# A change to a kernel

A Trainium2 kernel in raw Bass. Each change is traced through the code before it is run; then its result is given, and at the end why.

## The inputs

From the reference program:

~~~python
kernel_name = 'mk_recurrent_d1_jaxref_r8_442af5'
~~~

The reference program's inputs, by name, type and shape:

~~~text
L0_attn_x: float32 [2, 1024, 512]
L0_attn_Wq: float32 [512, 512]
L0_attn_Wkv: float32 [512, 256]
L0_attn_Wo: float32 [512, 512]
L0_attn_bo: float32 [512]
L0_ffn_gate_w: float32 [1376, 512]
L0_ffn_up_w: float32 [1376, 512]
L0_ffn_down_w: float32 [512, 1376]
L0_ffn_gate_a: float32 [16, 512]
L0_ffn_gate_b: float32 [1376, 16]
L0_ffn_up_a: float32 [16, 512]
L0_ffn_up_b: float32 [1376, 16]
L0_ffn_down_a: float32 [16, 1376]
L0_ffn_down_b: float32 [512, 16]
~~~

## The kernel

This version passes the check below. Parts that the changes do not touch are left out, as marked.

~~~python
from contextlib import ExitStack
from itertools import accumulate
import concourse.bass as bass
from concourse import mybir
F32 = mybir.dt.float32
F32R = mybir.dt.float32r
BF16 = mybir.dt.bfloat16
ACT = mybir.ActivationFunctionType
ALU = mybir.AluOpType
AX = mybir.AxisListType
P = 128
C = 512
LOWEST = -3.0e38
DMA = 16
B, T, D, F, R = 2, 1024, 512, 1376, 16
H, G = 32, 8
HD, REP = D // H, H // G
TOK = B * T
KT = D // P
NCH, TT = TOK // C, C // P
NT = TOK // P
NH = -(-F // P)
rows = [min(P, F - P * h) for h in range(NH)]
FULL = F // P
NBLK = H * HD // P + 1
N = B * G
QT = T // P
ROWS = 3 * HD
AUG = ROWS + 2
HALF_ROWS = P // 2
BESIDE_ROWS, LR = 32, 96
BT_COLS = [512, 512, F - 1024]
JOBS = [
# ... lines 34 to 37 left out
NJ = len(JOBS)
JOB_COLS = [max(col + q1 - q0 for _, q0, q1, col in job) for job in JOBS]
HALF = [0, 0, 0, 1, 1, 1, 1, 1, 1, 1]
HALF_END = {2: 0, 9: 1}
DIAGONAL = [[col for kt, q0, _, col in job if P * kt == q0] for job in JOBS]
MASKED = [j for j in range(NJ) if DIAGONAL[j]]
SLOTS = NJ * REP
TOGETHER = {0: [0], 2: [1, 2], 4: [3, 4], 6: [5, 6], 8: [7, 8], 9: [9]}
UNITS = [[(qt, 0, P * (qt + 1), 0, True) for qt in range(4)], []]
for _qt in range(4, QT):
    UNITS[1] += [(_qt, 0, 512, 0, False), (_qt, 512, P * (_qt - 3), 1, True)]
UNIT = [(2 * pair + odd, a, spec) for a in range(2) for pair in range(REP // 2) for spec in UNITS[a] for odd in range(2)]
NU = len(UNIT)
NU_A = REP * len(UNITS[0])
S_BANKS, ST_BANKS = 3, 2
STREAM = []
for _g in range(N):
    for _w in range(NU):
        STREAM.append(("unit", NU * _g + _w))
        if _w == NU_A + 1:
            STREAM.append(("turn", 2 * _g))
        if _w == 1 and _g:
            STREAM.append(("turn", 2 * _g - 1))
STREAM.append(("turn", 2 * N - 1))
POSITION = {entry: p for p, entry in enumerate(STREAM)}
LOAD, LOAD_V = 1, 19
FIRST_UNIT, UNIT_SLOTS = 6, 39
CONTEXT = 2
COPY_O = [15, 3]
STORE_O = [16, 4]
LOAD_SUMS = [24, 10]
INVERT = [29, 14]
STORE_INV = [31, 16]
LAST_SLOTS = 18
KEYS_BLOCK = NBLK - 1
LEADING = [(c, blk) for c in range(2) for blk in (KEYS_BLOCK, 0)]
BESIDE = {2: (0, 1), 3: (1, 1)}
AFTER = [(0, 2), (1, 2), (0, 3), (1, 3)] + [(c, blk) for blk in range(NBLK - 1) for c in (2, 3)]
PROJECTED = LEADING + [p for c in BESIDE for p in (BESIDE[c], (c, KEYS_BLOCK))] + AFTER
RAW_LOW, RAW_DOWN = 2 * NH, 2 * NH + 4
RAWS = RAW_DOWN + NH
STEPS = dict(turn=1, proj=KT, value=TT, fold=2, hidden=2 * KT, down_fold=2, down=NH, out=KT)
FIRST_HIDDEN = 6
SOON = 1
LOAD_AT, NORMALISE_AT, ROUND_AT, LOWER_AT = 5, 2, 4, 6
WO_STEPS = 2
def context_beside(t):
    if t >= NT - 2:
        return NT // 2 + t - (NT - 2)
    return t - 1 if 1 <= t <= NT // 2 else None
def bank_order():
    for c in range(2):
        for k in range(KT):
            yield "turn", c, k
    for c, blk in LEADING:
        yield "proj", c, blk
    for c in range(2):
        yield "value", c, 0
    for c in BESIDE:
        for k in range(KT):
            yield "turn", c, k
        yield ("proj", *BESIDE[c])
        yield "proj", c, KEYS_BLOCK
        yield "value", c, 0
    for i in range(2):
        yield "fold", 0, i
    for c, blk in AFTER[:SOON]:
        yield "proj", c, blk
    for h in range(NH):
        for c in range(NCH):
            yield "hidden", h, c
            if c == 1:
                if h + 1 < NH:
                    for i in range(2):
                        yield "fold", h + 1, i
                yield "proj", *AFTER[SOON + h]
    for h in range(NH):
        yield "down_fold", h, 0
    for t in range(NT):
        yield "down", t, 0
        if 1 <= t <= NT // 2:
            yield "out", t - 1, 0
    for t in range(NT // 2, NT):
        yield "out", t, 0
KEYS = list(bank_order())
NUMBER = {key: u for u, key in enumerate(KEYS)}
NUMBER_STEPS = dict(zip(KEYS, accumulate(STEPS[kind] for kind, *_ in KEYS)))
TOTAL = sum(STEPS[kind] for kind, *_ in NUMBER)
LEAD = sum(STEPS[kind] for (kind, *_), u in NUMBER.items() if u <= NUMBER["proj", 1, 0])
EARLY = NUMBER_STEPS[("proj", *AFTER[SOON - 1])] - FIRST_HIDDEN - LEAD
MIDDLE = SLOTS * N
TAIL = TOTAL - LEAD - EARLY - MIDDLE
def bank_places():
    last, turn, places, prior = [None] * 8, 0, {}, {}
    for u, (kind, a, b) in enumerate(KEYS):
        if kind == "hidden":
            used = (0, 1)
        elif u < 8:
            used = (u,)
        else:
            used, turn = (turn,), 1 - turn
        places[kind, a, b] = used
        prior[kind, a, b] = sorted({last[n] for n in used} - {None})
        for n in used:
            last[n] = u
    return places, prior
BANKS, PRIOR = bank_places()
def interleave(attention, background, background_first=False):
    done = 0
    while done < LEAD:
        done += next(background)
    if not background_first:
        next(attention)
    for slot in range(SLOTS * (N + 1) + LAST_SLOTS):
        if slot < SLOTS:
            due = LEAD - -EARLY * (slot + 1) // SLOTS
        elif slot < SLOTS * (N + 1):
            due = LEAD + EARLY + MIDDLE * (slot + 1 - SLOTS) // (SLOTS * N)
        else:
            due = LEAD + EARLY + MIDDLE + slot + 1 - SLOTS * (N + 1)
        while done < due:
            done += next(background)
        next(attention, None)
    for _ in background:
        pass
def rounds():
    for i in range(-1, N + 1):
        for n in range(SLOTS if i < N else LAST_SLOTS):
            yield i, n
def stream_slots():
    weight = [150 + spec[2] for _, _, spec in UNIT]
    slots, slot = [], -1
    for kind, n in STREAM:
        if kind == "unit" and n % 2 == 0:
            g, w = divmod(n, NU)
            even = SLOTS * g + FIRST_UNIT + UNIT_SLOTS * sum(weight[:w]) // sum(weight)
            even -= even % 2
            slot = even if even > slot else even + 1
        slots.append(slot)
    return slots
STREAM_SLOT = stream_slots()
def entries_due(i, n):
    return [p for p, slot in enumerate(STREAM_SLOT) if slot == SLOTS * (i + 1) + n]
def matmul_hi_lo(pe, out, lhs_hi, lhs_lo, rhs_hi, rhs_lo, start, stop):
    pe.matmul(out, lhs_hi, rhs_hi, start=start, stop=False)
    pe.matmul(out, lhs_hi, rhs_lo, start=False, stop=False)
    return pe.matmul(out, lhs_lo, rhs_hi, start=False, stop=stop)
def layer(nc, x, Wq, Wkv, Wo, bo, gate_w, up_w, down_w, low_a, low_b, low_a_down, low_b_down, out):
# ... lines 186 to 189 left out
    s = {n: nc.dram_tensor(f"scratch_{n}", shape, F32).ap() for n, shape in scratch.items()}
    with ExitStack() as ctx:
        def sbuf(stack, name, shape, dt=F32):
            return stack.enter_context(nc.sbuf_tensor(name, shape, dt))
        def in_place(stack, name, shape, part):
            with ExitStack() as brief:
                whole = sbuf(brief, name, shape)
            return whole, sbuf(stack, name + part, shape, F32R)
        def sem(name):
            return ctx.enter_context(nc.semaphore(name))
# ... lines 200 to 216 left out
        a_d, bT_d = bT[:, 0], bT[:, 1, 0:D]
        with ExitStack() as first:
            xh = sbuf(first, "x_hi", [P, NCH, KT, C], F32R)
            xl = sbuf(first, "x_lo", [P, NCH, KT, C], F32R)
            wqh = sbuf(first, "wq_hi", [P, KT, H * HD], F32R)
            wq, wql = in_place(first, "wq", [P, KT, H * HD], "_lo")
            ph = sbuf(first, "proj_hi", [P, 2, C], F32R)
            pl = sbuf(first, "proj_lo", [P, 2, C], F32R)
            with ExitStack() as own:
                xT = sbuf(own, "xT", [P, 2, KT, C])
# ... lines 227 to 259 left out
        def psum(name):
            return ctx.enter_context(nc.psum_tensor(name, [P, C], F32))
# ... lines 262 to 283 left out
        xn_ready = sem("xn_ready")
# ... lines 285 to 287 left out
        xT_lo_late = sem("xT_lo_late")
# ... lines 289 to 291 left out
        v_copied = sem("v_copied")
        v_stored = [sem(f"v_stored{i}") for i in range(2)]
# ... lines 294 to 299 left out
        w_hi = sem("w_hi_done")
        w_lo = sem("w_lo_done")
# ... lines 302 to 352 left out
        def bank_of(key):
            return (*bank, *sb_, *st, ob)[BANKS[key][0]]
        def wait_filled(engine, key):
            engine.wait_ge(filled, NUMBER[key] + 1)
        def raw_tile(n):
            return ring[:, n % 8].rearrange("p (k h) -> p k h", k=KT)[:, :, 0:rows[n // 2]]
        def folded(key):
            return bank_of(key)[:, :].rearrange("p (k h) -> p k h", k=KT)[:, :, 0:rows[key[1]]]
        def projection(c, blk):
            return PROJECTED.index((c, blk))
        def read_out(kind, a, b):
            if kind == "hidden":
                return (gate_read, NCH * a + b + 1), (up_read, NCH * a + b + 1)
            return dict(turn=(xT_copied, KT * a + b + 1), proj=(p_lo, (kind == "proj" and projection(a, b)) + 1), value=(v_copied, a + 1),
                        fold=(w_sum, 2 * a + b + 1), down_fold=(d_sum, a + 1), down=(y_done, a + 1),
                        out=(r1_done, a + 1))[kind],
        def low_down_piece(n):
            src = low_b_down if n == 3 else low_a_down[:, 512 * n:512 * n + BT_COLS[n]]
            return ring[0:LR, (RAW_LOW + n) % 8, 0:src.shape[-1]], src
        def low_down_split(n):
            return bT_d if n == 3 else a_d[:, 512 * n:512 * n + BT_COLS[n]]
        def projected(n):
            if 2 <= n < 4:
                return leading_hi[n - 2], leading_lo[n - 2]
            return ph[:, n % 2], pl[:, n % 2]
        def head_rows(h, n):
            return slice(64 * (h % 2), 64 * (h % 2) + n)
        block = ctx.enter_context(nc.Block())
        @block.gpsimd
        def _(pool):
# ... lines 383 to 397 left out
            def attention():
                for i, n in rounds():
                    j, h = divmod(n, REP)
                    if 0 <= i < N and h == REP - 1 and DIAGONAL[j]:
                        job = NJ * i + j
                        pool.wait_ge(exp_done, REP * (job + 1))
                        for col in DIAGONAL[j]:
                            blk = prob[:, job % 3, :, col:col + P]
                            ins = pool.affine_select(out=blk, in_=blk, compare_op=ALU.is_ge, fill=0.0, base=0,
                                                     pattern=[[0, REP], [1, P]], channel_multiplier=-1)
                        ins.then_inc(masked, 1)
                    yield
            def finish(h, c):
                hp, n = rows[h], NCH * h + c
                pool.wait_ge(gate_read, n + 1)
                pool.wait_ge(up_read, n + 1)
                pool.tensor_tensor(th[0:hp, n % 2], th[0:hp, n % 2], hid[0:hp, n % 2], ALU.mult).then_inc(tanh_used, 1)
                pool.wait_ge(tanh_used, n + 1)
                pool.tensor_tensor(hid[0:hp, n % 2], th[0:hp, n % 2], hid[0:hp, n % 2], ALU.add).then_inc(hid_done, 1)
            def low_weight(h, i):
                n = 2 * h + i
                pool.wait_ge(w_hi, n + 1)
                pool.tensor_tensor(wl[:, h % 2, i, :, 0:rows[h]], raw_tile(n), wh[:, h % 2, i, :, 0:rows[h]],
                                   ALU.subtract).then_inc(w_lo, 1)
            def low_down(h):
                hp = rows[h]
                pool.wait_ge(d_hi, h + 1)
                if h == NH - 1:
                    pool.wait_ge(d_lo, h)
                pool.tensor_tensor(dl[0:hp, h], ring[0:hp, (RAW_DOWN + h) % 8], dh[0:hp, h], ALU.subtract).then_inc(d_lo, 1)
            def low_hidden(h, c):
                hp, n = rows[h], NCH * h + c
                pool.wait_ge(hid_hi, n + 1)
                pool.wait_ge(hid_done, n + 1)
                pool.tensor_tensor(hid_l[0:hp, n % 2], hid[0:hp, n % 2], hid_h[0:hp, n % 2], ALU.subtract)\
                    .then_inc(hid_lo, 1)
            def low_context(t):
                pool.wait_ge(ch_done, t + 1)
                pool.tensor_tensor(cl[:, t % 3], cr[:, t % 3], ch[:, t % 3], ALU.subtract).then_inc(cl_done, 1)
            def low_x(c, kt):
                pool.wait_ge(xT_copied, KT * c + kt + 1)
                pool.tensor_tensor(xl[:, c, kt], xT[:, c % 2, kt], xh[:, c, kt], ALU.subtract).then_inc(xT_lo_late, 1)
            def low_query_weights(blk):
                cols = slice(blk * P, (blk + 1) * P)
                pool.wait_ge(wq_hi, blk + 1)
                pool.tensor_tensor(wql[:, :, cols], wq[:, :, cols], wqh[:, :, cols], ALU.subtract).then_inc(wq_lo, 1)
# ... lines 444 to 484 left out
                def add(t):
                    pool.wait_ge(x_again[t % 6], DMA * (t // 6 + 1))
                    pool.wait_ge(r2_done, t + 1)
                    pool.tensor_tensor(ring[:, t % 8], ring[:, t % 8], xt[:, t % 6], ALU.add).then_inc(r3_done, 1)
# ... lines 489 to 503 left out
        def _(sp):
            def load_x(c):
                if c >= 2:
                    wait_filled(sp, ("turn", c - 2, KT - 1))
                sp.dma_start(x_in[:, c % 2], x_rows[c]).then_inc(x_landed[c % 2], DMA)
            def load_first():
                for a in range(2):
                    sp.wait_ge(p_stored[a], 3 * DMA)
                sp.wait_ge(zero_stored, DMA * (B + 2))
                for h in range(2):
                    sp.dma_start(k[head_rows(h, ROWS), 0, 0:C].bitcast(F32), k_dram[0][:, 0:C]).then_inc(first_loaded[0], DMA)
                for h in range(REP):
                    sp.dma_start(q[head_rows(h, AUG), 0, h // 2, 0:C].bitcast(F32), q_dram[h][:, 0:C])\
                        .then_inc(first_loaded[h // 2], DMA)
            def store_projection(c, blk):
                n = projection(c, blk)
                b, t0 = divmod(c * C, T)
                sp.wait_ge(p_lo, n + 1)
                hi, lo = (tile.bitcast(F32) for tile in projected(n))
                if blk < KEYS_BLOCK:
                    dst = s["q"][b, blk * (P // HD):(blk + 1) * (P // HD), 0:ROWS, t0:t0 + C]\
                        .rearrange("h (j e) t -> h j e t", j=3)
                    parts = (hi, hi, lo)
                else:
                    dst = s["k"][:, b, :, :, t0:t0 + C]
                    parts = (hi, lo, hi)
                for j, part_ in enumerate(parts):
                    sp.dma_start(dst[:, j], part_).then_inc(p_stored[n % 2], DMA)
            def store_value(c):
                b, t0 = divmod(c * C, T)
                sp.wait_ge(v_copied, c + 1)
                sp.dma_start(s["v"][:, b].rearrange("g p t e -> p g t e")[:, :, t0 // P:t0 // P + TT],
                             vs[:, c % 2]).then_inc(v_stored[c % 2], DMA)
            def load_raw(n):
                if n in (0, 4):
                    wait_filled(sp, ("turn", 2 + n // 4, KT - 1))
                before = n - 8
                if before >= RAW_DOWN:
                    sp.wait_ge(d_lo, before - RAW_DOWN + 1)
                elif before >= RAW_LOW:
                    sp.wait_ge(low_lo, 2 + before - RAW_LOW + 1)
                elif before >= 0:
                    sp.wait_ge(w_lo, before + 1)
                if n < RAW_LOW:
                    h, i = divmod(n, 2)
                    dst, src = raw_tile(n), raw_weights[i][h, :, :, 0:rows[h]]
                elif n < RAW_DOWN:
                    dst, src = low_down_piece(n - RAW_LOW)
                else:
                    h = n - RAW_DOWN
                    dst, src = ring[0:rows[h], n % 8], down_w[h * P:h * P + rows[h]]
                sp.dma_start(dst, src).then_inc(raw_landed[n % 8], DMA)
            def load_more_raw(n):
                if n + 8 < RAWS:
                    load_raw(n + 8)
            def store_hidden(n):
                h, c = divmod(n, NCH)
                sp.wait_ge(hid_lo, n + 1)
                for j, part_ in enumerate((hid_h, hid_l)):
                    sp.dma_start(s["hid"][j, h, 0:rows[h], c * C:(c + 1) * C], part_[0:rows[h], n % 2].bitcast(F32))\
                        .then_inc(hid_stored[n % 2], DMA)
            def load_hidden(t):
                if t >= 2:
                    wait_filled(sp, ("down", t - 2, 0))
                else:
                    sp.wait_ge(zero_stored, (B + 2) * DMA)
                    for i in range(2):
                        sp.wait_ge(hid_stored[i], 2 * DMA * NH * NCH // 2)
                sp.dma_start(hin[:, t % 2].rearrange("p j h n -> p (j h) n").bitcast(F32),
                             s["hid"][:, :, :, t * P:(t + 1) * P].rearrange("j h p n -> p (j h) n"))\
                    .then_inc(hin_landed[t % 2], DMA)
            def load_out(t):
# ... lines 576 to 578 left out
                else:
                    wait_filled(sp, ("hidden", NH - 1, NCH - 1))
                if t % TT == 0:
                    sp.wait_ge(o_stored[a], DMA * (b + 1) * G)
# ... lines 583 to 587 left out
            def load_again(t):
                if t >= 6:
                    sp.wait_ge(r3_done, t - 5)
                sp.dma_start(xt[:, t % 6], x_tiles[t]).then_inc(x_again[t % 6], DMA)
            def store_out(t):
                sp.wait_ge(r3_done, t + 1)
                sp.dma_start(out_tiles[t], ring[:, t % 8]).then_inc(out_stored[t % 8], DMA)
            def background():
                for c in range(2):
                    yield KT * STEPS["turn"]
                    load_x(2 + c)
                for c, blk in LEADING:
                    yield STEPS["proj"]
                    store_projection(c, blk)
                    if (c, blk) == (0, 0):
                        load_first()
                for c in range(2):
                    yield STEPS["value"]
                    store_value(c)
                for c in BESIDE:
                    yield KT * STEPS["turn"]
                    for n in range(4 * (c - 2), 4 * (c - 2) + 4):
                        load_raw(n)
                    yield STEPS["proj"]
                    store_projection(*BESIDE[c])
                    yield STEPS["proj"]
                    store_projection(c, KEYS_BLOCK)
                    yield STEPS["value"]
                    store_value(c)
                yield 2 * STEPS["fold"]
                for c, blk in AFTER[:SOON]:
                    yield STEPS["proj"]
                    store_projection(c, blk)
                for h in range(NH):
                    for c in range(NCH):
                        yield STEPS["hidden"]
                        if h or c:
                            store_hidden(NCH * h + c - 1)
                        if h == NH - 1:
                            load_more_raw(RAW_LOW + c)
                        if h == 0 and c == 0 or h + 1 < NH and c == 2:
                            for i in range(2):
                                load_more_raw(2 * (h + c // 2) + i)
# ... lines 631 to 633 left out
                for h in range(NH):
# ... lines 635 to 641 left out
                    if h == 3:
                        store_hidden(NCH * NH - 1)
                    if h == 5:
                        load_hidden(0)
# ... lines 646 to 672 left out
            def attention():
                for i, n in rounds():
                    if n == LOAD and i + 1 < N:
# ... lines 676 to 683 left out
                        else:
                            sp.wait_ge(st_done, SLOTS * (g - 1))
                        cols = slice(0, T) if g else slice(C, T)
                        for h in range(2):
# ... lines 688 to 692 left out
                    if n == LOAD_V and i + 1 < N:
                        g = i + 1
                        for a in range(2):
                            sp.wait_ge(v_stored[a], DMA * (g % 2 + 1))
                        if g >= 3:
                            sp.wait_ge(pv_done, NJ * (g - 2))
# ... lines 699 to 751 left out
        def _(pe):
            def take_bank(key):
                for u in PRIOR[key]:
                    for read in read_out(*KEYS[u]):
                        pe.wait_ge(*read)
                return bank_of(key)
            def turn_x(c, kt):
                pe.wait_ge(xn_ready, c + 1)
                out_ = take_bank(("turn", c, kt))
                for t in range(TT):
                    mm = pe.transpose(out_[:, t * P:(t + 1) * P], x_in[:, c % 2, t, kt * P:(kt + 1) * P], ident[:, :])
                mm.then_inc(filled, 1)
                yield STEPS["turn"]
            def project(c, blk):
                if c < 2:
                    pe.wait_ge(xT_lo, KT * (c + 1))
                else:
                    pe.wait_ge(xT_lo_late, KT * (c - 1))
                if blk < KEYS_BLOCK:
                    pe.wait_ge(wq_lo, blk + 1)
                else:
                    pe.wait_ge(wk_lo, 1)
                out_ = take_bank(("proj", c, blk))
                for kt in range(KT):
                    if blk < KEYS_BLOCK:
                        lh, ll = (w[:, kt, blk * P:(blk + 1) * P] for w in (wqh, wql))
                    else:
                        lh, ll = (w[:, kt].rearrange("p g e -> p (g e)") for w in (wkh, wkl))
                    mm = matmul_hi_lo(pe, out_[:, :], lh, ll, xh[:, c, kt], xl[:, c, kt], kt == 0, kt == KT - 1)
                    if kt == KT - 1:
                        mm.then_inc(filled, 1)
                    yield 1
            def value(c):
                pe.wait_ge(xT_copied, KT * (c + 1))
                out_ = take_bank(("value", c, 0))
                for t in range(TT):
                    for kt in range(KT):
                        mm = pe.matmul(out_[:, t * P:(t + 1) * P], xT[:, c % 2, kt, t * P:(t + 1) * P],
                                       wkv[:, kt, :, 1], start=kt == 0, stop=kt == KT - 1)
                    if t == TT - 1:
                        mm.then_inc(filled, 1)
                    yield 1
            def fold(h, i):
                hp = rows[h]
                pe.wait_ge(low_lo, 2)
                out_ = take_bank(("fold", h, i))
                for kt in range(KT):
                    mm = pe.matmul(out_[:, kt * P:kt * P + hp], a_gu[:, i, kt * P:(kt + 1) * P],
                                   bT[:, i, h * P:h * P + hp], start=True, stop=True)
                    if kt == KT - 1:
                        mm.then_inc(filled, 1)
                    if kt % 2:
                        yield 1
            def hidden(h, c):
# ... lines 806 to 809 left out
                for cross in range(2):
                    if cross:
                        pe.wait_ge(crossed, NCH * h + c + 1)
                    for kt in range(KT):
                        for w_, x_ in ((wh, xh), (wl, xh), (wh, xl)):
                            for odd in range(2):
                                i = odd ^ cross
                                half = head_rows(odd, HALF_ROWS)
                                mm = pe.matmul(bank[i][0:hp, :], w_[half, h % 2, i, kt, 0:hp], x_[half, c, kt],
                                               start=not cross and kt == 0 and w_ is wh and x_ is xh,
                                               stop=cross == 1 and kt == KT - 1 and x_ is xl)
                        if kt == KT - 1:
                            mm.then_inc(filled if cross else crossed, 1)
                        yield 1
            def fold_down(h):
                hp = rows[h]
                pe.wait_ge(low_lo, 6)
                out_ = take_bank(("down_fold", h, 0))
                pe.matmul(out_[0:hp, :], a_d[:, h * P:h * P + hp], bT_d[:, :], start=True, stop=True).then_inc(filled, 1)
                yield STEPS["down_fold"]
            def down(t):
                pe.wait_ge(hin_landed[t % 2], DMA * (t // 2 + 1))
                out_ = take_bank(("down", t, 0))
                for h in range(NH):
                    hp = rows[h]
                    if t == 0:
                        pe.wait_ge(d_lo, h + 1)
                    mm = matmul_hi_lo(pe, out_[:, :], hin[0:hp, t % 2, 0, h], hin[0:hp, t % 2, 1, h], dh[0:hp, h], dl[0:hp, h],
                                      h == 0, h == NH - 1)
                    if h == NH - 1:
                        mm.then_inc(filled, 1)
                    yield 1
            def output(t):
                pe.wait_ge(wo_lo, KT)
                pe.wait_ge(cl_done, t + 1)
                out_ = take_bank(("out", t, 0))
                for kb in range(KT):
                    mm = matmul_hi_lo(pe, out_[:, :], ch[:, t % 3, kb], cl[:, t % 3, kb], woh[:, kb], wol[:, kb],
                                      kb == 0, kb == KT - 1)
                    if kb == KT - 1:
                        mm.then_inc(filled, 1)
                    yield 1
            def background():
                pe.wait_ge(id_made, 2)
                for c in range(2):
                    for kt in range(KT):
                        yield from turn_x(c, kt)
                for c, blk in LEADING:
                    yield from project(c, blk)
                for c in range(2):
                    yield from value(c)
                for c in BESIDE:
                    for kt in range(KT):
                        yield from turn_x(c, kt)
                    yield from project(*BESIDE[c])
                    yield from project(c, KEYS_BLOCK)
                    yield from value(c)
                for i in range(2):
                    yield from fold(0, i)
                for c, blk in AFTER[:SOON]:
                    yield from project(c, blk)
                for h in range(NH):
                    for c in range(NCH):
                        yield from hidden(h, c)
                        if c == 1:
                            if h + 1 < NH:
                                for i in range(2):
                                    yield from fold(h + 1, i)
                            yield from project(*AFTER[SOON + h])
                for h in range(NH):
                    yield from fold_down(h)
                for t in range(NT):
                    yield from down(t)
                    if 1 <= t <= NT // 2:
                        yield from output(t - 1)
                for t in range(NT // 2, NT):
                    yield from output(t)
            def wait_score_bank(p):
                if p >= S_BANKS:
                    kind, n = STREAM[p - S_BANKS]
                    pe.wait_ge(s_read if kind == "unit" else m_copied, n + 1)
            def score_pair(n):
                g, w = divmod(n, NU)
                h, a, (qt, k0, wd, _, _) = UNIT[w]
                if g == 0 and a == 0 and w % (NU_A // 2) == 0:
                    pe.wait_ge(first_loaded[h // 2], (2 if h else 4) * DMA)
                elif w % (NU_A // 2) == 0 if g and a == 0 else not g and (w - NU_A) % ((NU - NU_A) // 2) == 0:
                    pe.wait_ge(loaded[g % 2][h // 2], (2 if h else 4) * DMA * (g // 2 + 1))
                if n == 0:
                    pe.wait_ge(ones_put, 4 * DMA)
                    pe.wait_ge(xT_copied, 2 * KT)
                p = POSITION["unit", n]
                for odd in range(2):
                    wait_score_bank(p + odd)
                for odd in range(2):
                    half = head_rows(odd, HALF_ROWS)
                    pe.matmul(sb_[(p + odd) % S_BANKS][:, 0:wd], q[half, g % 2, h // 2, qt * P:(qt + 1) * P],
                              k[half, g % 2, k0:k0 + wd], start=True, stop=True).then_inc(s_done, 1)
            def turn_max(n):
                p = POSITION["turn", n]
                pe.wait_ge(m_split, n + 1)
                wait_score_bank(p)
                pe.transpose(sb_[p % S_BANKS][0:REP * QT, 0:P], neg_pad[:, n % 2], ident[:, :]).then_inc(m_turned, 1)
            def scores_t(i, n):
                j, h = divmod(n, REP)
                at = SLOTS * i + n
                if h == 0 and (j == 0 or HALF[j] > HALF[j - 1]):
                    pe.wait_ge(m_landed[HALF[j]], REP * DMA * (i + 1))
                if at >= ST_BANKS:
# ... lines 919 to 943 left out
            def attention():
                for i, n in rounds():
                    if 0 <= i < N and n % 2 == 0:
                        scores_t(i, n)
                    for p in entries_due(i, n):
                        kind, m = STREAM[p]
                        if kind == "turn":
                            turn_max(m)
                        elif m % 2 == 0:
                            score_pair(m)
                    j, h = divmod(n, REP)
                    last = NJ * i + j - 1
                    if h == CONTEXT and 0 <= last < NJ * N:
                        for back in TOGETHER.get(last % NJ, []):
                            context(last - last % NJ + back)
# ... lines 959 to 961 left out
        def _(act):
            def root(c):
                act.wait_ge(ln, 8 * c + 3)
                nc.scalar.activation(small[:, 1], small[:, 0], ACT.Sqrt).then_inc(std_ready, 1)
            def round_x(c, kt):
                key = ("turn", c, kt)
                wait_filled(act, key)
                nc.scalar.activation(xh[:, c, kt], bank_of(key)[:, :], ACT.Copy).then_inc(xT_hi, 1)
            def copy_x(c, kt):
                if c >= 2:
                    wait_filled(act, ("value", c - 2, 0))
                else:
                    act.wait_ge(xT_lo, KT * c + kt + 1)
                nc.scalar.activation(xT[:, c % 2, kt], bank_of(("turn", c, kt))[:, :], ACT.Copy).then_inc(xT_copied, 1)
            def round_query_weights(blk):
                cols = slice(blk * P, (blk + 1) * P)
                act.wait_ge(wq_landed, DMA)
                nc.scalar.activation(wqh[:, :, cols], wq[:, :, cols], ACT.Copy).then_inc(wq_hi, 1)
            def split_projection(c, blk):
                key = ("proj", c, blk)
                n = projection(c, blk)
                wait_filled(act, key)
                if n >= 4:
                    act.wait_ge(p_stored[n % 2], 3 * DMA * (n // 2))
                nc.scalar.activation(projected(n)[0], bank_of(key)[:, :], ACT.Copy).then_inc(p_hi, 1)
            def copy_value(c):
                key = ("value", c, 0)
                wait_filled(act, key)
                if c >= 2:
                    act.wait_ge(v_stored[c % 2], DMA)
                nc.scalar.activation(vs[:, c % 2].rearrange("p g t e -> p t g e"),
                                     bank_of(key)[:, :].rearrange("p (t g e) -> p t g e", t=TT, g=G),
                                     ACT.Copy).then_inc(v_copied, 1)
            def split_low_b():
                act.wait_ge(low_landed, 2 * DMA)
                nc.scalar.activation(bT[:, :, :], b_raw, ACT.Copy).then_inc(low_hi, 1)
            def split_low_a():
                for i in range(2):
                    act.wait_ge(v_stored[i], DMA * NCH // 2)
                act.wait_ge(xn_ready, NCH)
                nc.scalar.activation(a_gu[:, :, :], a_raw, ACT.Copy).then_inc(low_hi, 1)
            def split_low_down(n):
                raw = RAW_LOW + n
                if n == 0:
                    wait_filled(act, ("fold", NH - 1, 1))
                act.wait_ge(raw_landed[raw % 8], DMA * (raw // 8 + 1))
                nc.scalar.activation(low_down_split(n), low_down_piece(n)[0], ACT.Copy).then_inc(low_hi, 1)
            def split_weight(h, i):
                n = 2 * h + i
                act.wait_ge(w_sum, n + 1)
                nc.scalar.activation(wh[:, h % 2, i, :, 0:rows[h]], raw_tile(n), ACT.Copy).then_inc(w_hi, 1)
            def read_gate(h, c):
                key = ("hidden", h, c)
                hp = rows[h]
                n = NCH * h + c
                wait_filled(act, key)
                if n:
                    act.wait_ge(up_read, n)
                nc.scalar.activation(gs[0:hp], bank[0][0:hp, :], ACT.Copy, scale=0.5).then_inc(gate_copied, 1)
                if n >= 2:
                    act.wait_ge(hid_stored[n % 2], 2 * DMA * (n // 2))
                nc.scalar.activation(th[0:hp, n % 2], bank[0][0:hp, :], ACT.Tanh, scale=0.5).then_inc(gate_read, 1)
            def split_down(h):
                hp = rows[h]
                act.wait_ge(d_sum, h + 1)
                nc.scalar.activation(dh[0:hp, h], ring[0:hp, (RAW_DOWN + h) % 8], ACT.Copy).then_inc(d_hi, 1)
            def split_wo(kb):
                act.wait_ge(wo_landed, 2 * DMA)
                nc.scalar.activation(woh[:, kb], wo[:, kb], ACT.Copy).then_inc(wo_hi, 1)
            def split_hidden(n):
                hp = rows[n // NCH]
                act.wait_ge(hid_done, n + 1)
                nc.scalar.activation(hid_h[0:hp, n % 2], hid[0:hp, n % 2], ACT.Copy).then_inc(hid_hi, 1)
            def tanh_y(t):
                key = ("down", t, 0)
                wait_filled(act, key)
                if t:
                    act.wait_ge(y_done, t)
                nc.scalar.activation(yt[:, :], bank_of(key)[:, :], ACT.Tanh, scale=0.5).then_inc(yt_done, 1)
            def split_context(t):
                act.wait_ge(cn_done, t + 1)
                if t >= 3:
                    wait_filled(act, ("out", t - 3, 0))
                nc.scalar.activation(ch[:, t % 3], cr[:, t % 3], ACT.Copy).then_inc(ch_done, 1)
            def background():
                root(0)
                act.wait_ge(wk_landed, DMA)
                nc.scalar.activation(wkh[:, :, :, :], wkv[:, :, :, 0], ACT.Copy).then_inc(wk_hi, 1)
                for kt in range(KT):
                    yield STEPS["turn"]
                    round_x(0, kt)
                root(1)
                round_query_weights(0)
                for kt in range(KT):
                    yield STEPS["turn"]
                    round_x(1, kt)
                for kt in range(KT):
                    copy_x(0, kt)
                root(2)
                for c, blk in LEADING:
                    if c == 1 and blk == KEYS_BLOCK:
                        root(3)
                        split_low_b()
                        for kt in range(KT):
                            copy_x(1, kt)
                    yield STEPS["proj"]
                    split_projection(c, blk)
                for blk in range(1, NBLK - 1):
                    round_query_weights(blk)
                for c in range(2):
                    yield STEPS["value"]
                    copy_value(c)
                for c in BESIDE:
                    for kt in range(KT):
                        yield STEPS["turn"]
                        round_x(c, kt)
                        copy_x(c, kt)
                    yield STEPS["proj"]
                    split_projection(*BESIDE[c])
                    yield STEPS["proj"]
                    split_projection(c, KEYS_BLOCK)
                    yield STEPS["value"]
                    copy_value(c)
                split_low_a()
                for i in range(2):
                    yield STEPS["fold"]
                    split_weight(0, i)
                for c, blk in AFTER[:SOON]:
                    yield STEPS["proj"]
                    split_projection(c, blk)
                for h in range(NH):
                    for c in range(NCH):
                        yield KT
                        if h or c:
                            split_hidden(NCH * h + c - 1)
                        if h == NH - 1:
                            split_low_down(c)
# ... lines 1099 to 1110 left out
                for h in range(NH):
                    yield STEPS["down_fold"]
                    split_down(h)
                    if h == 0:
                        split_hidden(NCH * NH - 1)
                for t in range(NT):
                    if t == 0:
# ... lines 1118 to 1133 left out
            def exponential(i, n):
                j, h = divmod(n, REP)
                job, at = NJ * i + j, SLOTS * i + n
                act.wait_ge(st_done, at + 1)
                if job == 0 and h == 0:
# ... lines 1139 to 1146 left out
            def copy_max(n):
                g, a = divmod(n, 2)
                act.wait_ge(m_turned, n + 1)
                if g:
                    act.wait_ge(m_landed[a], REP * DMA * g)
                nc.scalar.activation(neg_rows[:, a], sb_[POSITION["turn", n] % S_BANKS][0:REP * QT, 0:P],
                                     ACT.Copy).then_inc(m_copied, 1)
            def copy_context(g, a):
                act.wait_ge(pv_done, NJ * g + (NJ if a else 3))
                if g:
                    act.wait_ge(o_stored[a], DMA * g)
                else:
                    act.wait_ge(ones_put, 4 * DMA)
                nc.scalar.activation(o_sb[:, a], ob[:, :], ACT.Copy).then_inc(o_copied, 1)
            def attention():
                for i, n in rounds():
                    if 0 <= i < N:
                        exponential(i, n)
                    for p in entries_due(i, n):
                        kind, m = STREAM[p]
                        if kind == "turn":
                            copy_max(m)
                    for a in range(2):
                        if n == COPY_O[a] and 0 <= i - a < N:
                            copy_context(i - a, a)
                    yield
            interleave(attention(), background(), background_first=True)
        @block.vector
        def _(dve):
            def layernorm(c):
                base, sl = 8 * c, c % 2
                def step(n, ins):
                    ins.then_inc(ln, 1)
                    dve.wait_ge(ln, base + n + 1)
                if c:
                    dve.wait_ge(x_landed[sl], DMA * ((c + 1) // 2))
                for t in range(TT):
                    if c == 0:
                        dve.wait_ge(x0_landed[t], DMA)
                    ins = dve.bn_stats(stats[:, t], x_in[:, sl, t])
                step(0, ins)
                for t in range(TT):
                    ins = dve.bn_aggr(mv[:, t], stats[:, t])
                step(1, ins)
                ve, std, y, a, r = (small[:, n] for n in range(5))
                step(2, dve.tensor_scalar(ve, mv[:, :, 1], 1e-5, None, ALU.add))
                dve.wait_ge(std_ready, c + 1)
                step(3, dve.reciprocal(y, std))
                step(4, dve.tensor_tensor(a, y, y, ALU.mult))
                step(5, dve.tensor_tensor(r, a, ve, ALU.mult))
                step(6, dve.tensor_scalar(a, r, -0.5, 1.5, ALU.mult, ALU.add))
                step(7, dve.tensor_tensor(r, y, a, ALU.mult))
                for t in range(TT):
                    ins = dve.tensor_scalar(x_in[:, sl, t], x_in[:, sl, t], mv[:, t, 0:1], r[:, t:t + 1],
                                            ALU.subtract, ALU.mult)
                ins.then_inc(xn_ready, 1)
            def low_x(c, kt):
                dve.wait_ge(xT_hi, KT * c + kt + 1)
                dve.tensor_tensor(xl[:, c, kt], bank_of(("turn", c, kt))[:, :], xh[:, c, kt], ALU.subtract).then_inc(xT_lo, 1)
            def low_projection(c, blk):
                key = ("proj", c, blk)
                n = projection(c, blk)
                hi, lo = projected(n)
                dve.wait_ge(p_hi, n + 1)
                if n == 3:
                    dve.wait_ge(zero_stored, DMA * (B + 2))
                dve.tensor_tensor(lo, bank_of(key)[:, :], hi, ALU.subtract).then_inc(p_lo, 1)
            def low_of_low(n, part_, raw, at):
                dve.wait_ge(low_hi, n + 1)
                dve.tensor_tensor(part_[at], raw[at], part_[at], ALU.subtract).then_inc(low_lo, 1)
            def low_of_low_down(n):
                at = slice(2 * BESIDE_ROWS, 3 * BESIDE_ROWS) if n == 3 else slice(BESIDE_ROWS, 2 * BESIDE_ROWS)
                dst = low_down_split(n)[at]
                dve.wait_ge(low_hi, 2 + n + 1)
                dve.tensor_tensor(dst, low_down_piece(n)[0][at], dst, ALU.subtract).then_inc(low_lo, 1)
            def add_weight(h, i):
                key, n = ("fold", h, i), 2 * h + i
                dve.wait_ge(raw_landed[n % 8], DMA * (n // 8 + 1))
                wait_filled(dve, key)
                dve.tensor_tensor(raw_tile(n), folded(key), raw_tile(n), ALU.add).then_inc(w_sum, 1)
            def read_up(h, c):
                hp = rows[h]
                n = NCH * h + c
                wait_filled(dve, ("hidden", h, c))
                if n >= 2:
                    dve.wait_ge(hid_stored[n % 2], 2 * DMA * (n // 2))
                elif n == 0:
                    for i in range(2):
                        dve.wait_ge(v_stored[i], DMA * NCH // 2)
                dve.wait_ge(gate_copied, n + 1)
                dve.tensor_tensor(hid[0:hp, n % 2], bank[1][0:hp, :], gs[0:hp], ALU.mult).then_inc(up_read, 1)
            def add_down(h):
                key, hp, n = ("down_fold", h, 0), rows[h], RAW_DOWN + h
                dve.wait_ge(raw_landed[n % 8], DMA * (n // 8 + 1))
                wait_filled(dve, key)
                dve.tensor_tensor(ring[0:hp, n % 8], bank_of(key)[0:hp, :], ring[0:hp, n % 8], ALU.add).then_inc(d_sum, 1)
            def low_wo(kb):
                dve.wait_ge(wo_hi, kb + 1)
                dve.tensor_tensor(wol[:, kb], wo[:, kb], woh[:, kb], ALU.subtract).then_inc(wo_lo, 1)
            def gate_y(t):
                key = ("down", t, 0)
                dve.wait_ge(yt_done, t + 1)
                if t >= 8:
                    dve.wait_ge(out_stored[t % 8], DMA)
                dve.scalar_tensor_tensor(out=ring[:, t % 8], in0=yt[:, :], scalar=1.0, in1=bank_of(key)[:, :],
                                         op0=ALU.add, op1=ALU.mult).then_inc(y_done, 1)
            def normalise(t):
                dve.wait_ge(c_landed[t % 3], 2 * DMA * (t // 3 + 1))
                dve.tensor_tensor(cr[:, t % 3], cr[:, t % 3], rr[:, t % 3], ALU.mult).then_inc(cn_done, 1)
            def combine(t):
                key = ("out", t, 0)
                wait_filled(dve, key)
                if t:
                    dve.wait_ge(r2_done, t)
                dve.tensor_tensor(r1[:, :], bank_of(key)[:, :], bias[:, :], ALU.add).then_inc(r1_done, 1)
                dve.wait_ge(r1_done, t + 1)
                dve.wait_ge(y_done, t + 1)
                dve.scalar_tensor_tensor(out=ring[:, t % 8], in0=r1[:, :], scalar=0.5, in1=ring[:, t % 8],
                                         op0=ALU.mult, op1=ALU.mult).then_inc(r2_done, 1)
            def background():
                layernorm(0)
                layernorm(1)
                for c in range(2):
                    for kt in range(KT):
                        yield STEPS["turn"]
                        low_x(c, kt)
                layernorm(2)
                for c, blk in LEADING:
                    yield STEPS["proj"]
                    low_projection(c, blk)
                    if (c, blk) == (0, 0):
                        layernorm(3)
                low_of_low(0, bT, b_raw, slice(2 * BESIDE_ROWS, 3 * BESIDE_ROWS))
                yield 2 * STEPS["value"]
                for c in BESIDE:
                    yield KT * STEPS["turn"]
                    yield STEPS["proj"]
                    low_projection(*BESIDE[c])
                    yield STEPS["proj"]
                    low_projection(c, KEYS_BLOCK)
                    yield STEPS["value"]
                low_of_low(1, a_gu, a_raw, slice(BESIDE_ROWS, 2 * BESIDE_ROWS))
                for i in range(2):
                    yield STEPS["fold"]
                    add_weight(0, i)
                for c, blk in AFTER[:SOON]:
                    yield STEPS["proj"]
                    low_projection(c, blk)
                for h in range(NH):
                    for c in range(NCH):
                        yield KT
                        if h == NH - 1:
                            low_of_low_down(c)
# ... lines 1300 to 1344 left out
            def split_max(g, a):
                n = 2 * g + a
                tiles = slice(4 * a, 4 * a + 4)
                dve.wait_ge(s_read, NU * g + (NU if a else NU_A))
                dve.tensor_reduce(neg[:, :, tiles], part[:, :, tiles, :], AX.X, ALU.max, negate=True).then_inc(m_step, 1)
                dve.wait_ge(m_step, 2 * n + 1)
                if n >= 2:
                    dve.wait_ge(m_turned, n - 1)
                dve.tensor_copy(neg_parts[:, a, :, 0].bitcast(F32R), neg[:, :, tiles]).then_inc(m_step, 1)
                dve.wait_ge(m_step, 2 * n + 2)
                dve.tensor_tensor(neg_parts[:, a, :, 1].bitcast(F32R), neg[:, :, tiles], neg_parts[:, a, :, 0],
                                  ALU.subtract).then_inc(m_split, 1)
            def invert(g, a):
                dve.wait_ge(sums_landed[a], DMA * (g + 1))
                if g:
                    dve.wait_ge(r_stored[a], DMA * g)
                dve.reciprocal(inv[:, a], sums[:, a]).then_inc(inv_done, 1)
            def attention():
                for i, n in rounds():
                    for p in entries_due(i, n):
                        kind, m = STREAM[p]
                        if kind == "unit":
                            maximum(m)
                            if m % NU in (NU_A - 1, NU - 1):
                                split_max(m // NU, m % NU // (NU - 1))
                    for a in range(2):
                        if n == INVERT[a] and 0 <= i - a < N:
                            invert(i - a, a)
                    yield
            interleave(attention(), background(), background_first=True)
_INS = ['x', 'Wq', 'Wkv', 'Wo', 'bo']
_INS = [f"L0_attn_{n}" for n in _INS] + [f"L0_ffn_{n}" for n in ('gate_w', 'up_w', 'down_w')]
def kernel(**inputs):
# ... lines 1378 to 1380 left out
    def beside(*factors):
        wide = np.zeros((LR, len(factors), factors[0].shape[1]), factors[0].dtype)
        for j in range(3):
            for i, factor in enumerate(factors):
                wide[BESIDE_ROWS * j:BESIDE_ROWS * j + R, i] = factor
        return wide
# ... lines 1387 to 1400 left out
    args = [nc.dram_tensor(name, a.shape, mybir.dt.from_np(a.dtype), kind="ExternalInput").ap() for name, a in arrays.items()]
    shape = inputs["L0_attn_x"].shape
    args.append(nc.dram_tensor("out", shape, F32, kind="ExternalOutput").ap())
# ... lines 1404 to 1407 left out
~~~

## The check

Each version is built for the chip and then run in the instruction-level simulator with its race detector on. The run must end, and the outputs must be finite and agree with the reference within bounds. A version can fail by a data race, a semaphore race, a deadlock, NaN or inf, wrong values, a read of memory that it has not written, or a refusal by the build. The simulator fills memory that was never written with NaN and refuses most reads of bytes that still belong to an earlier tile.

## Change 1, to the kernel above

~~~diff
--- before.py
+++ after.py
@@ -62,6 +62,7 @@
 POSITION = {entry: p for p, entry in enumerate(STREAM)}
 LOAD, LOAD_V = 1, 19
 FIRST_UNIT, UNIT_SLOTS = 6, 39
+FIRST_OF_ALL, FIRST_SLOTS = 0, 45
 CONTEXT = 2
 COPY_O = [15, 3]
 STORE_O = [16, 4]
@@ -96,9 +97,9 @@
     for c in BESIDE:
         for k in range(KT):
             yield "turn", c, k
+        yield "value", c, 0
         yield ("proj", *BESIDE[c])
         yield "proj", c, KEYS_BLOCK
-        yield "value", c, 0
     for i in range(2):
         yield "fold", 0, i
     for c, blk in AFTER[:SOON]:
@@ -123,7 +124,7 @@
 NUMBER = {key: u for u, key in enumerate(KEYS)}
 NUMBER_STEPS = dict(zip(KEYS, accumulate(STEPS[kind] for kind, *_ in KEYS)))
 TOTAL = sum(STEPS[kind] for kind, *_ in NUMBER)
-LEAD = sum(STEPS[kind] for (kind, *_), u in NUMBER.items() if u <= NUMBER["proj", 1, 0])
+LEAD = sum(STEPS[kind] for (kind, *_), u in NUMBER.items() if u <= NUMBER["value", 1, 0])
 EARLY = NUMBER_STEPS[("proj", *AFTER[SOON - 1])] - FIRST_HIDDEN - LEAD
 MIDDLE = SLOTS * N
 TAIL = TOTAL - LEAD - EARLY - MIDDLE
@@ -170,7 +171,8 @@
     for kind, n in STREAM:
         if kind == "unit" and n % 2 == 0:
             g, w = divmod(n, NU)
-            even = SLOTS * g + FIRST_UNIT + UNIT_SLOTS * sum(weight[:w]) // sum(weight)
+            first, width = (FIRST_UNIT, UNIT_SLOTS) if g else (FIRST_OF_ALL, FIRST_SLOTS)
+            even = SLOTS * g + first + width * sum(weight[:w]) // sum(weight)
             even -= even % 2
             slot = even if even > slot else even + 1
         slots.append(slot)
@@ -608,12 +610,12 @@
                     yield KT * STEPS["turn"]
                     for n in range(4 * (c - 2), 4 * (c - 2) + 4):
                         load_raw(n)
+                    yield STEPS["value"]
+                    store_value(c)
                     yield STEPS["proj"]
                     store_projection(*BESIDE[c])
                     yield STEPS["proj"]
                     store_projection(c, KEYS_BLOCK)
-                    yield STEPS["value"]
-                    store_value(c)
                 yield 2 * STEPS["fold"]
                 for c, blk in AFTER[:SOON]:
                     yield STEPS["proj"]
@@ -861,9 +863,9 @@
                 for c in BESIDE:
                     for kt in range(KT):
                         yield from turn_x(c, kt)
+                    yield from value(c)
                     yield from project(*BESIDE[c])
                     yield from project(c, KEYS_BLOCK)
-                    yield from value(c)
                 for i in range(2):
                     yield from fold(0, i)
                 for c, blk in AFTER[:SOON]:
@@ -996,9 +998,7 @@
                 act.wait_ge(low_landed, 2 * DMA)
                 nc.scalar.activation(bT[:, :, :], b_raw, ACT.Copy).then_inc(low_hi, 1)
             def split_low_a():
-                for i in range(2):
-                    act.wait_ge(v_stored[i], DMA * NCH // 2)
-                act.wait_ge(xn_ready, NCH)
+                act.wait_ge(xT_lo_late, 2 * KT)
                 nc.scalar.activation(a_gu[:, :, :], a_raw, ACT.Copy).then_inc(low_hi, 1)
             def split_low_down(n):
                 raw = RAW_LOW + n
@@ -1008,6 +1008,9 @@
                 nc.scalar.activation(low_down_split(n), low_down_piece(n)[0], ACT.Copy).then_inc(low_hi, 1)
             def split_weight(h, i):
                 n = 2 * h + i
+                if n == 0:
+                    for odd in range(2):
+                        act.wait_ge(v_stored[odd], DMA * NCH // 2)
                 act.wait_ge(w_sum, n + 1)
                 nc.scalar.activation(wh[:, h % 2, i, :, 0:rows[h]], raw_tile(n), ACT.Copy).then_inc(w_hi, 1)
             def read_gate(h, c):
@@ -1059,13 +1062,12 @@
                     copy_x(0, kt)
                 root(2)
                 for c, blk in LEADING:
-                    if c == 1 and blk == KEYS_BLOCK:
-                        root(3)
-                        split_low_b()
-                        for kt in range(KT):
-                            copy_x(1, kt)
                     yield STEPS["proj"]
                     split_projection(c, blk)
+                for kt in range(KT):
+                    copy_x(1, kt)
+                root(3)
+                split_low_b()
                 for blk in range(1, NBLK - 1):
                     round_query_weights(blk)
                 for c in range(2):
@@ -1076,12 +1078,12 @@
                         yield STEPS["turn"]
                         round_x(c, kt)
                         copy_x(c, kt)
+                    yield STEPS["value"]
+                    copy_value(c)
                     yield STEPS["proj"]
                     split_projection(*BESIDE[c])
                     yield STEPS["proj"]
                     split_projection(c, KEYS_BLOCK)
-                    yield STEPS["value"]
-                    copy_value(c)
                 split_low_a()
                 for i in range(2):
                     yield STEPS["fold"]
@@ -1274,17 +1276,15 @@
                 for c, blk in LEADING:
                     yield STEPS["proj"]
                     low_projection(c, blk)
-                    if (c, blk) == (0, 0):
-                        layernorm(3)
+                layernorm(3)
                 low_of_low(0, bT, b_raw, slice(2 * BESIDE_ROWS, 3 * BESIDE_ROWS))
                 yield 2 * STEPS["value"]
                 for c in BESIDE:
-                    yield KT * STEPS["turn"]
+                    yield KT * STEPS["turn"] + STEPS["value"]
                     yield STEPS["proj"]
                     low_projection(*BESIDE[c])
                     yield STEPS["proj"]
                     low_projection(c, KEYS_BLOCK)
-                    yield STEPS["value"]
                 low_of_low(1, a_gu, a_raw, slice(BESIDE_ROWS, 2 * BESIDE_ROWS))
                 for i in range(2):
                     yield STEPS["fold"]
~~~

### Trace

1. Hunks in order.
 - New constants `FIRST_OF_ALL, FIRST_SLOTS = 0, 45`; they feed only `stream_slots`.
 - `bank_order`: for c = 2, 3 the value key goes before the two proj keys. This alters `NUMBER`, `BANKS`, `PRIOR`.
 - `LEAD` ends at value 1 instead of proj (1, 0).
 - `stream_slots`: group 0 starts at slot 0 with width 45.
 - SP, PE, ACT and DVE backgrounds: value moves before the projections. Touches `filled`, `v_copied`, `v_stored`, `p_lo`, `xT`, `vs`, `ph`, `pl`.
 - `split_low_a` loses its `v_stored` and `xn_ready` waits and gains `xT_lo_late`. `split_weight(0, 0)` gains `v_stored`.
 - ACT: `copy_x(1, kt)`, `root(3)`, `split_low_b()` move after all LEADING projections.
 - DVE: `layernorm(3)` moves after all LEADING projections; one yield merges turns and value.

2. Do the four engines that issue or consume keys keep the same order as `KEYS`? PE issues turn(2, 0..3), value(2), proj n=4, proj n=5, turn(3, ..), value(3), n=6, n=7, fold. `filled` rises by one per key in that order, and `wait_filled` uses `NUMBER[key] + 1`. `bank_order` was changed identically, and `value`, `turn_x` and `project` each increment once. Counts agree. `PROJECTED` is not changed, so n, `p_hi`, `p_lo` and `p_stored` thresholds keep their meaning.

3. Banks. From u = 8 banks alternate 0, 1: LEADING 0,1,0,1; values 0,1; turn(2) 0,1,0,1; value(2) 0; n=4 1; n=5 0; turn(3) 1,0,1,0; value(3) 1; n=6 0; n=7 1; fold 0,1. `PRIOR` is computed from the same list. The value(2) wait is turn(2, 2), `xT_copied` >= 11; n=5 waits `v_copied` >= 3; turn(3, 0) waits `p_lo` >= 5. Each is the last reader: `copy_x` follows `round_x` on ACT, and for c < 2 `copy_x` waits `xT_lo`, so DVE's bank read is covered too.

4. Can the delayed `copy_x(1, kt)` deadlock or leave a bank in use? The turns of c = 1 sit in places 4..7: `sb_[2]`, both `st`, `ob`. LEADING proj use banks 0 and 1, whose priors are turn(0, 0) and turn(0, 1), copied before LEADING. No LEADING key waits on `xT_copied` above 4. `value(1)` waits 8 and comes later. The first score waits `xT_copied, 2 * KT`, which closes the reuse of `sb_`. Scores_t writes to `st` are later on the same PE. No cycle.

5. `root(3)` against `layernorm(3)`. DVE runs low_projection n = 0..3, then layernorm(3) to `ln` = 27, then waits `std_ready` 4. ACT runs the four splits, copies (needing `xT_lo` 8, already issued), then root(3) waits 27. PE's LEADING priors need `p_lo` 1 and 2 only, values need 3 and 4, all issued before layernorm(3). `load_x(3)` waits turn(1, 3), issued long before. `low_of_low(0)` waits `low_hi` 1 from split_low_b, next on ACT. This closes.

6. `xT` reuse. `copy_x(2)` waits filled of value(0), `copy_x(3)` waits value(1). Pool's late low_x reads `xT` after `xT_copied`. `project(2)` waits `xT_lo_late` 4, `project(3)` waits 8. Pool's background order is left out, but its low_x calls depend on ACT copies that precede value(2). Pool's visible attention has no wait while i = -1.

7. `vs` reuse: `copy_value(2)` waits `v_stored[0]` 16, `copy_value(3)` waits `v_stored[1]` 16. SP stores values 0 and 1 before BESIDE. SP's load_raw waits only turns, so its store of value(2) is not in a cycle with ACT. For n = 4, ACT waits `p_stored[0]` 96, supplied by n = 0 and 2.

8. Removed waits in `split_low_a`. `xT_lo_late` 8 implies every `xT_copied` of c = 2, 3, hence the turn matmuls, hence `xn_ready` 4: that order survives transitively. The last `xT` read by matmul is value(3), whose fill ACT awaited in `copy_value(3)`. The `v_stored` 32 wait now sits before the first `wh` write; Pool's `wl` follows `w_hi`; DVE's `hid` has its own wait at n == 0. Could `a_gu` itself overlap `vs`? The layout lines are left out, so no fault can be shown.

9. Moving split_low_b behind ACT's writes of `leading_hi` and `xT[:, 1]`: would these clobber `b_raw`? Before the change DVE's low_of_low(0) read `b_raw` after low_projection n = 3 and with no order against copy_x(1), so overlap would already have failed there. Later `bT` writing is consumed by `fold` after `low_lo` 2.

10. Slots of group 0. UNITS give NU_A = 16, NU = 48, weight total 25632. New pairs: w=0 slot 0; w=2 45*556/25632 = 0, so slot 1; w=4 slot 2; w=8 slot 6; w=10 slot 7; w=16 45*7520/25632 = 13, slot 12; turn 0 slot 12; w=46 45*24308/25632 = 42, slot 42. Group 1 begins at 46, above 42. The order is monotone. The final slot was 42 under 6 and 39 too, so later rounds see the same timing.

11. Are data ready at slot 0? `score_pair(0)` waits `first_loaded[0]` 64: two k and two q DMAs, issued by `load_first` after (0, 0). Units of a = 0 use qt 0..3, k0 = 0, inside 0:C. At w = 16 the wait is `loaded[0][0]`, issued by SP at slot 1 after store_projection(1, 0). SP needs only store_value(1) first, and ACT runs copy_value(1) before its slot 0, since due(0) = LEAD + 1 exceeds LEAD.

12. Interleaving. EARLY is 8+8+16+4+4-6 = 34, so LEAD + EARLY is unchanged and later dues agree. Due(s) = LEAD + ceil(34(s+1)/40). DVE's merged yield gives 8, carrying no DVE work. At slot 12 ACT waits `m_turned` 1; PE reached it after due(11) = 11, inside project n=4, which needs `xT_copied` 12 and Pool. ACT at due 12 has already run all turns of c = 2 and copy_value(2). For turn(3, 1) PE needs `p_lo` 6 once due exceeds 17; DVE then runs low_projection n=5 before that slot's maxima. No cycle appears.

13. No buffer grows and no operand changes type. The riskiest new access is the `a_gu` write without `v_stored`; the `xT_lo_late` wait and the wait moved to `split_weight` cover the visible hazards. An unseen overlap with `vs` is the remaining risk. The forecast is a pass.

Verdict before the run: it passes the check (chance of passing: 80 in 100).

### Result

The version passed the check. It also gave the right result on a Trainium2 chip.

## Why change 1 passed

A near version failed with a data race:

~~~text
RaceCondition: Single-core race (core 0)
WRITE(w_lo) without proper synchronization with prior op READ(v_sb) that updates v_stored1 to 32, but this WRITE only waited on v_stored1 >= 16. The prior op is SDMA packets on HWDGE queue of SP (qSPDynamicHW) engines 0,1,2,3,4,5,6,7,8,9,10,11,12,13,14,15 (#65 on engine 0).
Prior Instruction I-910 :  SP DMACopy wait:S[v_copied]>=4 out=[dt.float32@scratch_v_set+16448:[[128, 128], [32768, 8], [1, 64]]] in=[dt.float32@v_sb_set+512:[[1024, 128], [64, 8], [1, 64]]] queue=qSPDynamicHW mode=Copy oob_is_err=True cce_op=AluOpType.bypass single_packet=False ant_dge_precooked=True  update:S[v_stored1]+=16
[cut]
~~~

From that version to this one:

~~~diff
--- before.py
+++ after.py
@@ -1009,4 +1009,7 @@
             def split_weight(h, i):
                 n = 2 * h + i
+                if n == 0:
+                    for odd in range(2):
+                        act.wait_ge(v_stored[odd], DMA * NCH // 2)
                 act.wait_ge(w_sum, n + 1)
                 nc.scalar.activation(wh[:, h % 2, i, :, 0:rows[h]], raw_tile(n), ACT.Copy).then_inc(w_hi, 1)
~~~

The weakest place is the reuse of the value buffer's bytes by the low weights. `store_value(3)` reads `vs[:, 1]` by DMA after `v_copied` reaches 4 and raises `v_stored[1]` to 32. Pool's `low_weight` writes `wl` after waiting only for `w_hi`, so the order must arrive through ACT.

In the earlier kernel `split_low_a` waited for `DMA * NCH // 2` = 32 on both `v_stored` semaphores before any `w_hi` increment. The change removes those waits. ACT would then have awaited only 16 on `v_stored[1]`, in `copy_value(3)`.

The near version shows this. Its message pairs WRITE(w_lo) with READ(v_sb), wanting 32 where the write had waited for `v_stored1 >= 16`. This version adds, in `split_weight` at `n == 0`, `act.wait_ge(v_stored[odd], DMA * NCH // 2)`. It stands before the first `w_hi` increment, so Pool inherits it.

The rule that a DMA's data is settled only at its full semaphore count comes from the Trainium skill's DMA page. The overlap of the two buffers comes from the message. The new wait on `xT_lo_late` of 8 in `split_low_a` comes after every turn and copy of c = 2 and 3, and so keeps the order that `xn_ready` gave.

The trace in hindsight. The forecast was right. Step 8 decided it: the wait "now sits before the first `wh` write; Pool's `wl` follows `w_hi`".

Step 9 is false in "with no order against copy_x(1)". In the old order `copy_x(1, kt)` preceded projection 3 on ACT, and `low_projection` waited for `p_hi` 4 before `low_of_low(0)`.

Step 6 is false for c = 3 in "ACT copies that precede value(2)": `copy_x(3, kt)` comes after `copy_value(2)` on ACT. Only the copies of c = 2 precede it.

Step 13 names the `a_gu` write as riskiest; the near message names `w_lo`.

Steps 6, 8 and 12 leaned on left-out Pool or layout lines. The pass settles the doubt over `a_gu` and `vs` for this build.

To carry over. When a wait on DMA stores is moved or removed from one engine, follow every later write to bytes those stores read, including another engine's writes that inherit the wait through a semaphore, and check that the full final count still comes first.
